# A change to a kernel

A Trainium2 kernel in Tile for eight cores. Each change is traced through the code before it is run; then its result is given, and at the end why.

## The inputs

From the reference program:

~~~python
kernel_name = 'mk_xattn_seq_d2_seqx_r8_a01c1d'
~~~

The reference program's inputs, by name, type and shape, before any split over the cores:

~~~text
x: bfloat16 [2, 512, 128]
ctx_768: bfloat16 [2, 154, 96]
L0_xattn_Wq: bfloat16 [128, 128]
L0_xattn_bq: bfloat16 [128]
L0_xattn_Wk: bfloat16 [96, 128]
L0_xattn_bk: bfloat16 [128]
L0_xattn_Wv: bfloat16 [96, 128]
L0_xattn_bv: bfloat16 [128]
L0_xattn_Wo: bfloat16 [128, 128]
L0_xattn_bo: bfloat16 [128]
L0_xattn_ln_g: bfloat16 [128]
L0_xattn_ln_b: bfloat16 [128]
L0_xattn_W1: bfloat16 [128, 512]
L0_xattn_b1: bfloat16 [512]
L0_xattn_W2: bfloat16 [512, 128]
L0_xattn_b2: bfloat16 [128]
L1_xattn_Wq1: bfloat16 [128, 1024]
L1_xattn_Wk1: bfloat16 [128, 1024]
L1_xattn_Wv1: bfloat16 [128, 1024]
L1_xattn_Wo1: bfloat16 [1024, 128]
L1_xattn_bo1: bfloat16 [128]
L1_xattn_Wq2: bfloat16 [128, 1024]
L1_xattn_Wk2: bfloat16 [96, 1024]
L1_xattn_Wv2: bfloat16 [96, 1024]
L1_xattn_Wo2: bfloat16 [1024, 128]
L1_xattn_bo2: bfloat16 [128]
L1_xattn_Wp: bfloat16 [128, 1024]
L1_xattn_bp: bfloat16 [1024]
L1_xattn_Wf: bfloat16 [512, 128]
L1_xattn_bf: bfloat16 [128]
L1_xattn_g1: bfloat16 [128]
L1_xattn_b1: bfloat16 [128]
L1_xattn_g2: bfloat16 [128]
L1_xattn_b2: bfloat16 [128]
L1_xattn_g3: bfloat16 [128]
L1_xattn_b3: bfloat16 [128]
~~~

## The kernel

This version passes the check below. Parts that the changes do not touch are left out, as marked.

~~~python
import numpy as np
import ml_dtypes
from concourse import mybir
import concourse.bass as bass
AF = mybir.ActivationFunctionType
OP = mybir.AluOpType
BF = mybir.dt.bfloat16
F32 = mybir.dt.float32
P = 128
SAFE_LO, SAFE_HI = 1e-30, 1e30
EXPSET = "natural_log_exp_and_others"
GELUSET = "gelu_and_others"
def input_shard_spec():
    return {
        "x": ("core_a", ("core_b", "hbm"), None),
        "ctx_768": ("core_a", None, None),
        "L1_xattn_Wq1": (None, ("core_a", "core_b", "hbm")),
        "L1_xattn_Wk1": (None, ("core_a", "core_b", "hbm")),
        "L1_xattn_Wq2": (None, ("core_b", "hbm")),
        "L1_xattn_Wk2": (None, ("core_b", "hbm")),
        "L1_xattn_Wv2": (None, ("core_b", "hbm")),
    }
def _consts():
    p = np.arange(P)
    bd = (p[:, None] // 32 == p[None, :] // 32).astype(np.float32)
    h = np.arange(16)
    live = (p[:, None] % 32 < 26)
    m0 = ((p[:, None] // 32 == h[None, :] // 4) & live).astype(np.float32)
    m2 = ((p[:, None] // 32 == h[None, :] % 4) & live).astype(np.float32)
    mj = ((p[:, None] // 8) % 4 == np.arange(4)[None, :]).astype(np.float32)
    hm = (p[:, None] // 8 == h[None, :]).astype(np.float32)
    return np.concatenate([bd, m0, m2, mj, hm], axis=1).astype(ml_dtypes.bfloat16)
def _ind4():
    ind4 = np.zeros((4, 4, P))
    for c in range(4):
        ind4[c, c] = 1
    return ind4.reshape(4, 512).astype(ml_dtypes.bfloat16)
def kernel(tc, ins, outs):
# ... lines 39 to 44 left out
    slot0 = nc.tensor.snap((ppid // 4) * 4)
    slotv = nc.vector.snap((nc.vector.partition_id() // 4) * 4)
    slotp = nc.gpsimd.snap((nc.gpsimd.partition_id() // 4) * 4)
    ctab = nc.inline_tensor(_consts(), name="ctab")
    itab = nc.inline_tensor(_ind4(), name="itab")
    with (
# ... lines 51 to 56 left out
        tc.psum_pool(name="po", bufs=2) as po,
        tc.psum_pool(name="pss", bufs=2) as pss,
    ):
        def after(inst, first):
            tc.add_manual_dep(inst.ins, first.ins.name,
                              mybir.DependencyInfo(mybir.DependencyClass.NoSync, mybir.DependencyReason.DATA),
                              reason="order")
        def wt(name, shape, src, eng):
            t = wp.tile(shape, BF, name=name)
            last[0] = eng.dma_start(out=t[:], in_=src)
            return t
        last = [None]
        def row(src, n=1):
            return src[:].rearrange("(a f) -> a f", a=n)
        zero = wp.tile([P, 8], BF, name="zero")
        seen = wp.tile([P, 2, 8], BF, name="seen")
        nc.vector.memset(zero[:], 0.0)
        zf = wp.tile([P, P], BF, name="zf")
        nc.vector.memset(zf[:], 0.0)
        def fill(t, n, prev):
            for _ in range(n):
                if t.dtype == BF:
                    m = nc.tensor.transpose(t, zf[:], zf[:])
                else:
                    m = nc.tensor.matmul(t, lhsT=zf[:], rhs=zf[:], start=True, stop=True)
                if prev is not None:
                    after(m, prev)
            return m
        seent = pm.tile([P, P], F32, tag="m", name="seenp")
        seenp = seent[0:1, 0:1]
        sni = nc.tensor.matmul(seenp, lhsT=zero[:, 0:1], rhs=zero[:, bass.ds(slot0, 1)], start=True, stop=True)
        ident_t = wp.tile([P, P], BF, name="ident")
        nc.vector.memset(ident_t[:], 0.0)
        idi = nc.gpsimd.affine_select(out=ident_t[:], in_=ident_t[:], compare_op=OP.not_equal, fill=1.0, base=0,
                                      pattern=[[-1, P]], channel_multiplier=1)
        ident = ident_t[:]
# ... lines 93 to 95 left out
        vc = wp.tile([P, len(vlist)], BF, name="vc")
        rows = wp.tile([1, 5, P], BF, name="rows")
        rlist = [("bo", L0), ("b2", L0), ("bo1", L1), ("bo2", L1), ("bf", L1)]
        roff = {n: i for i, (n, f) in enumerate(rlist)}
        def vload(n, f, eng):
            i = col[(n, f is L0)]
            last[0] = eng.dma_start(out=vc[:, i:i + 1], in_=f(n)[:].rearrange("(p a) -> p a", a=1))
        def rload(n, f, eng):
            last[0] = eng.dma_start(out=rows[:, roff[n], :], in_=row(f(n)))
        sp, act, gp = nc.sync, nc.scalar, nc.gpsimd
        cx = wt("cx", [77, 2, 96], ins["ctx_768"][0].rearrange("(p two) f -> p two f", two=2), sp)
        x0 = wt("x0", [P, P], ins["x"][0], act)
# ... lines 108 to 110 left out
        vload("bq", L0, act)
        tables = {"last": nc.scalar.preload_act_table_set(EXPSET)}
        after(tables["last"], last[0])
        vload("bv", L0, gp)
        after(last[0], idi)
        wv0 = wt("wv0", [96, P], L0("Wv")[:, :], sp)
        wk2 = wt("wk2", [96, 256], L1("Wk2")[:, :], sp)
        wv2 = wt("wv2", [96, 256], L1("Wv2")[:, :], sp)
        rload("bo", L0, gp)
        wo0 = wt("wo0", [P, P], L0("Wo")[:, :], gp)
        vload("ln_g", L0, gp)
        vload("ln_b", L0, gp)
        b1r = wt("b1r", [4, P], row(L0("b1"), 4), gp)
        ind4 = wt("ind4", [4, 512], itab[:, :], gp)
        rload("b2", L0, gp)
        vload("g1", L1, gp)
        vload("b1", L1, gp)
        gpl = last[0]
        wq2 = wt("wq2", [P, 256], L1("Wq2")[:, :], sp)
        wq1 = wt("wq1", [P, P], L1("Wq1")[:, :], sp)
# ... lines 131 to 133 left out
        wv1 = wt("wv1", [P, 1024], L1("Wv1")[:, :], sp)
        wo1 = wt("wo1", [P, 8, P], L1("Wo1").rearrange("(c p) f -> p c f", p=P), sp)
        rload("bo1", L1, sp)
        vload("g2", L1, sp)
# ... lines 138 to 151 left out
        ones = wp.tile([1, P], BF, name="ones")
        onesc = wp.tile([P, 1], BF, name="onesc")
        nc.vector.memset(onesc[:], 1.0)
        nc.vector.memset(ones[:], 1.0)
        eps = wp.tile([P, 1], F32, name="eps")
        nc.vector.memset(eps[:], 1e-5)
        v0m = ap.tile([P, 16, 9], BF, name="v0m")
        v0l = ap.tile([P, 16, 9], BF, name="v0l")
        vo = ap.tile([P, 16, 65], BF, name="vo")
        ctxT = ap.tile([96, 160], BF, name="ctxT")
        KM, KL, VM, VL, XW = 0, 512, 640, 900, 965
        xco = ap.tile([P, XW], BF, name="xco")
# ... lines 164 to 170 left out
        def misc(shape, dt=F32, nm="m"):
            return pm.tile(shape, dt, tag="m", name=nm)
        def rowbias(ps, n, start, stop):
            nc.tensor.matmul(ps, lhsT=ones[:, 0:ps.shape[0]], rhs=rows[:, roff[n], :], start=start, stop=stop)
        def c_(n, l0=False):
            i = col[(n, l0)]
            return vc[:, i:i + 1]
        nc.vector.tensor_copy(seen[:, 0, 0:1], zero[:, bass.ds(slotv, 1)])
        after(nc.gpsimd.tensor_copy(seen[:, 1, 0:1], zero[:, bass.ds(slotp, 1)]), gpl)
        fill(seent[:], 9, sni)
        tcx = misc([96, 2, 80], BF, nm="tcx")
        for i in range(2):
            tci = nc.tensor.transpose(tcx[:, i, 0:77], cx[:, i, :], ident[0:77, 0:77])
        nc.vector.tensor_copy(ctxT[:, 0:154].rearrange("p (a b) -> p a b", a=2), tcx[:, :, 0:77])
        tx = misc([P, P], BF, nm="tx")
        fill(tx[:], 2, tci)
        txi = nc.tensor.transpose(tx[:], x0[:], ident)
        xT = ap.tile([P, P], BF, name="xT")
        xti = nc.vector.tensor_copy(xT[:], tx[:])
        ctxl4 = ap.tile([96, 4, 32], BF, name="ctxl4")
        ctxL = ctxl4[:].rearrange("p a b -> p (a b)")
        kpl = po.tile([P, P], F32, tag="o", name="kpl")
        kpm = po.tile([P, P], F32, tag="o", name="kpm")
# ... lines 194 to 197 left out
        qps = [pss.tile([P, P], F32, tag="s", name="qps") for _ in range(2)]
# ... lines 199 to 201 left out
        k0m = ap.tile([P, P], BF, name="k0m")
        k0l = ap.tile([P, P], BF, name="k0l")
        bqm = ap.tile([P, 1], F32, name="bqm")
        mjf = ap.tile([P, 1], F32, name="mjf")
# ... lines 206 to 210 left out
        after(bqi, mji)
        nc.scalar.copy(k0m[:], kpm[:])
        qb = [ap.tile([P, 3, P], BF, name="qb0"), ap.tile([P, 1, P], BF, name="qb1")]
        qbi = nc.vector.scalar_tensor_tensor(qb[0][:], in0=qps[0][:].unsqueeze(1).broadcast_to([P, 3, P]), scalar=c_("bq", True),
# ... lines 215 to 217 left out
        el = ap.tile([P, 512], BF, name="el")
        e0 = ap.tile([P, 4, 512], BF, name="e0")
        sl = po.tile([P, 4, P], F32, tag="o", name="sl")
# ... lines 221 to 225 left out
        for gq in range(2):
            s = pss.tile([P, 2, 4, P], F32, tag="s", name="s")
            for b in range(2):
                for u in range(2):
                    g = gq * 2 + u
                    s0i = nc.tensor.matmul(s[:, u, part[b], :], lhsT=k0m[32 * g:32 * g + 32, :], rhs=qb[b][32 * g:32 * g + 32, :, :],
                                     start=True, stop=True, tile_position=(32 * g, 0))
            tables["last"] = nc.scalar.activation(e0[:, 2 * gq:2 * gq + 2, :].rearrange("p u f -> p (u f)"),
                                                  s[:].rearrange("p u b f -> p (u b f)"), AF.Exp, scale=sc0)
        for t, v in ((ctxl4[:], ctxT[:, 128:160].unsqueeze(1).broadcast_to([96, 4, 32])), (v0l[:, :, 8:9], m0.unsqueeze(2))):
            after(nc.vector.tensor_copy(t, v), qbi)
        vps = misc([P, 2, P], nm="vps")
        nc.tensor.matmul(vps[:, 0, :], lhsT=ctxT[:, 0:128], rhs=wv0[:], start=True, stop=True)
        nc.tensor.matmul(vps[:, 1, :], lhsT=ctxL, rhs=wv0[:], start=True, stop=True)
# ... lines 240 to 242 left out
        k2 = ap.tile([P, 2, 160], BF, name="k2")
        t = misc([P, 2, 160], nm="k2ps")
        for i in range(2):
            after(nc.tensor.matmul(t[:, i, :], lhsT=wk2[:, i * P:(i + 1) * P], rhs=ctxT[:], start=True, stop=True), s0i)
# ... lines 247 to 254 left out
        wT = ap.tile([P, 4, P], BF, name="wT")
        def wturn(a, ws, pe=None, dve=None):
            t = misc([P, 2, P], BF, nm="wTp")
            for i, w in enumerate(ws):
                tr = nc.tensor.transpose(t[:, i, :], w, ident)
                if pe is not None:
                    after(tr, pe)
            ev = nc.vector.tensor_copy(wT[:, a:a + 2, :], t[:])
            if dve is not None:
                after(ev, dve)
        wturn(2, (wq2[:, 0:P], wq2[:, P:2 * P]))
        identf = wp.tile([P, P], F32, name="identf")
        after(nc.vector.tensor_copy(identf[:], ident), qbi)
        o0 = po.tile([P, 16, 9], F32, tag="o", name="o0")
        first = None
        for j in range(4):
            mm = nc.tensor.matmul(o0[:, j::4, :], lhsT=el[:, j * P:(j + 1) * P], rhs=v0l[:, j::4, :],
                                  start=(j == 0), stop=False, skip_group_check=True)
            if j == 0:
                first = mm
            else:
                after(mm, first)
        for h in range(16):
            g, j = h // 4, h % 4
            o0i = nc.tensor.matmul(o0[:, h, :], lhsT=e0[:, g, j * P:(j + 1) * P], rhs=v0m[:, h, :],
                             start=False, stop=(h == 15), skip_group_check=True)
        rall = ap.tile([P, 48, 1], F32, name="rall")
        r0 = rall[:, 0:16]
        nc.vector.reciprocal(r0, o0[:, :, 8:9])
        a0 = ap.tile([P, P], BF, name="a0")
        nc.vector.tensor_tensor(a0[:].rearrange("p (h d) -> p h d", h=16), o0[:, :, 0:8],
                                r0.broadcast_to([P, 16, 8]), op=OP.mult)
        ta = misc([P, P], BF, nm="ta")
        fill(ta[:], 8, o0i)
        tai = nc.tensor.transpose(ta[:], a0[:], ident)
        aT = ap.tile([P, P], BF, name="aT")
        ati = nc.vector.tensor_scalar(aT[:], ta[:], scalar1=c_("bv", True), scalar2=None, op0=OP.add)
        ops = po.tile([P, P], F32, tag="o", name="ops")
        rowbias(ops[:], "bo", True, False)
        opi = nc.tensor.matmul(ops[:], lhsT=aT[:], rhs=wo0[:], start=False, stop=True)
        wturn(0, (wq1[:], wk1[:]), tai, ati)
        hti, mvi, hni, tpi = [None], [None], [None], [None]
        def layernorm_T(src, gname, bname, l0, tag, then_gelu, keep=None, mid=None, tp=None):
            st = dp.tile([P, 6], F32, name="st", tag="st")
            mv = dp.tile([P, 2], F32, name="mv", tag="mv")
            nc.vector.bn_stats(st[:], src)
            mvi[0] = nc.vector.bn_aggr(mv[:], st[:])
            lv = dp.tile([P, 1], F32, name="lv", tag="lv")
            rs = dp.tile([P, 1], F32, name="rs", tag="rs")
            ln = nc.scalar.activation(lv[:], mv[:, 1:2], AF.Ln, bias=eps[:])
            ex = nc.scalar.activation(rs[:], lv[:], AF.Exp, scale=-0.5)
            if tables:
                after(ln, tables["last"])
                tables["last"] = ex
                if then_gelu:
                    tables["last"] = nc.scalar.preload_act_table_set(GELUSET)
                    after(tables["last"], ex)
            if keep is not None:
                after(nc.vector.tensor_copy(keep, src), mvi[0])
# ... lines 314 to 316 left out
            hn = dp.tile([P, P], BF, name="hn", tag="hn")
            hni[0] = nc.vector.tensor_scalar(hn[:], src, scalar1=mv[:, 0:1], scalar2=rs[:], op0=OP.subtract, op1=OP.mult)
            if tp is None:
                tp = misc([P, P], BF, nm="tp")
            tpi[0] = nc.tensor.transpose(tp[:], hn[:], ident)
            hT = ap.tile([P, P], BF, name="hT" + tag)
            hti[0] = nc.vector.tensor_scalar(hT[:], tp[:], scalar1=c_(gname, l0), scalar2=c_(bname, l0),
                                             op0=OP.mult, op1=OP.add)
            return hT
        hpst = [pss.tile([P, 2, P], F32, tag="s", name="hps") for _ in range(2)]
        fps = po.tile([P, P], F32, tag="o", name="fps")
        xo = ap.tile([P, P], F32, name="xo")
        fpi = [None]
        def residual0():
            after(nc.vector.tensor_tensor(xo[:], ops[:], x0[:], op=OP.add), mvi[0])
            rowbias(fps[:], "b2", True, False)
            fpi[0] = nc.tensor.matmul(fps[:], lhsT=identf[:], rhs=xo[:], start=False, stop=False)
        mps = []
        for u in range(2):
            t = misc([P, P], nm="mps")
            mpi = nc.tensor.matmul(t[:], lhsT=wT[64 * u:64 * u + 64, 0, :], rhs=wT[64 * u:64 * u + 64, 1, :],
                                   start=True, stop=True, tile_position=(64 * u, 0))
# ... lines 339 to 342 left out
        mo = ap.tile([P, 2 * P], BF, name="mo")
        for u in range(2):
            after(nc.vector.tensor_copy(mo[:, u * P:(u + 1) * P], mps[u][:]), mvi[0])
        mall = ap.tile([P, 8, 2 * P], BF, name="mall")
# ... lines 347 to 350 left out
        hg = ap.tile([P, 4, P], BF, name="hg")
        for H in range(2):
            hps = hpst[H]
            fill(hps[:, 0, :], 6 - 3 * H, fpi[0] if H else tpi[0])
            nc.tensor.matmul(hps[:], lhsT=b1r[:], rhs=ind4[:, 256 * H:256 * H + 256], start=True, stop=False)
            for c in range(2):
                k = 2 * H + c
                hmm = nc.tensor.matmul(hps[:, c, :], lhsT=w1[:, k * P:(k + 1) * P], rhs=hT[:], start=False, stop=(c == 1))
            gl = nc.scalar.activation(hg[:, 2 * H:2 * H + 2, :], hps[:], AF.Gelu)
            after(gl, tables["last"])
            tables["last"] = gl
        tables["last"] = nc.scalar.preload_act_table_set(EXPSET)
        after(tables["last"], gl)
        tp1 = misc([P, P], BF, nm="tp")
        fill(tp1[:], 5, hmm)
        for c in range(4):
            f4 = nc.tensor.matmul(fps[:], lhsT=hg[:, c, :], rhs=w2[:, c, :], start=False, stop=(c == 3))
        x1 = ap.tile([P, P], F32, name="x1")
        fill(tp1[:], 18, f4)
        xnT = layernorm_T(fps[:], "g1", "b1", False, "1", False, x1[:], None, tp1)
        gT = ap.tile([P, 16, P], BF, name="gT")
        gmm = [None]
        def gproj(g):
            t = pm.tile([P, 4, P], F32, tag="m", name="gps") if g % 2 == 0 else po.tile([P, 4, P], F32, tag="o", name="gps")
            if g == 0:
                fill(t[:, 0, :], 5, tpi[0])
            for i in range(4):
                h = 4 * g + i
                gmm[0] = nc.tensor.matmul(t[:, i, :], lhsT=mall[:, h // 2, (h % 2) * P:(h % 2 + 1) * P], rhs=xnT[:],
                                          start=True, stop=True)
                if g > 1:
                    after(gmm[0], smm[0])
            if g != 1:
                nc.vector.tensor_copy(gT[:, 4 * g:4 * g + 4, :], t[:])
            else:
                nc.scalar.copy(gT[:, 4 * g:4 * g + 4, :], t[:])
        gproj(0)
        gproj(1)
        for b in range(2):
            t = pm.tile([P, 8, 64], F32, tag="m", name="vp") if b == 0 else po.tile([P, 8, 64], F32, tag="o", name="vp")
            vpi = nc.tensor.matmul(t[:], lhsT=xnT[:], rhs=wv1[:, 512 * b:512 * b + 512], start=True, stop=True)
            after(vpi, gmm[0])
            if b == 0:
                nc.vector.tensor_copy(vo[:, 0:8, 0:64], t[:])
            else:
                nc.scalar.copy(vo[:, 8:16, 0:64], t[:])
        xall = ap.tile([P, 8, P], BF, name="xall")
        va = [ap.tile([P, 8, 260], BF, name="va%d" % g) for g in range(4)]
        xca = ap.tile([P, 8, XW], BF, name="xca")
        own = [vo[:, 4 * g:4 * g + 4, :].rearrange("p a d -> p (a d)") for g in range(4)]
        xg = ap.tile([P, 8, P], BF, name="xg")
        cg = ap.tile([96, 8, 160], BF, name="cg")
        moves = [(xall, xnT[:])] + list(zip(va, own)) + [(xca, xco[:]), (xg, x0[:]), (cg, ctxT[:])]
        cct = tc.collective(replica_groups=groups, shared_outs=[m[0][:] for m in moves], sems=len(moves))
        cc = cct.__enter__()
        def send(k):
            cc.remote_dma_broadcast_einops(moves[k][0][:], moves[k][1], remote_sem=cc.sems[k], repeat="R p f -> S p R f")
        def recv_(k):
            cc.wait_inc(cc.sems[k], 16, acquire=[moves[k][0][:]])
        send(0)
        recv_(0)
        for k in range(1, 5):
            send(k)
        def xslot(c):
            return xall[:, bass.ds(slot0 + c, 1), :].rearrange("p a f -> p (a f)")
        on = ap.tile([P, 16, 64], BF, name="on")
        oT = ap.tile([P, 8, P], BF, name="oT")
        def vslot(c, g, i):
            return vx[g][:, c, 65 * i:65 * i + 65]
        pe_last = [None]
        def chain(inst):
            if pe_last[0] is not None:
                after(inst, pe_last[0])
            pe_last[0] = inst
        def norm(ops_, g, base, on):
            r = rall[:, base + 4 * g:base + 4 * g + 4]
            nc.vector.reciprocal(r, ops_[:, :, 64:65])
            nc.vector.tensor_tensor(on[:, 4 * g:4 * g + 4, :], ops_[:, :, 0:64], r.broadcast_to([P, 4, 64]), op=OP.mult)
        def turn(g, on, oT, ev, tag="m"):
            t = {"m": pm, "s": pss, "o": po}[tag].tile([P, 2, P], BF, tag=tag, name="oTp")
            for i in range(2):
                chain(nc.tensor.transpose(t[:, i, :], on[:, 4 * g + 2 * i:4 * g + 2 * i + 2, :].rearrange("p a d -> p (a d)"), ident))
            ev(oT[:, 2 * g:2 * g + 2, :], t[:])
        def proj(g, oT, wo, y):
            for i in range(2):
                k = 2 * g + i
                chain(nc.tensor.matmul(y, lhsT=oT[:, k, :], rhs=wo[:, k, :], start=False, stop=(k == 7)))
        smm = [None]
        def scores(g, cp):
            s = pss.tile([P, 2, 512], F32, tag="s", name="s")
            if smm[0] is None:
                fill(s[:, 0, 0:P], 5, vpi)
            for u in range(2):
                smm[0] = nc.tensor.matmul(s[:, u, :], lhsT=xslot(2 * cp + u),
                                 rhs=gT[:, 4 * g:4 * g + 4, :].rearrange("p a b -> p (a b)"), start=True, stop=True)
                if pe_last[0] is not None:
                    chain(smm[0])
            e = ep.tile([P, 2, 512], BF, tag="e", name="e")
            tables["last"] = nc.scalar.activation(e[:], s[:], AF.Exp, scale=0.125)
            return e
        units = [(g, cp) for g in range(4) for cp in range(2)]
# ... lines 452 to 456 left out
        for u in range(2):
            t = pm.tile([P, 2, 160], F32, tag="m", name="kk") if u else po.tile([P, 2, 160], F32, tag="o", name="kk")
            sl_ = slice(64 * u, 64 * u + 64)
            for i in range(2):
                mm = nc.tensor.matmul(t[:, i, :], lhsT=wT[sl_, 2 + i, :], rhs=k2[sl_, i, :], start=True, stop=True,
                                      tile_position=(64 * u, 0))
                after(mm, smm[0])
            for lo, hi, n in ((KM, KL, P), (KL, VM, 32)):
                off = 0 if n == P else P
                dst = xco[:, lo:hi].rearrange("p (i u s) -> p u i s", i=2, u=2)[:, u]
                nc.vector.tensor_copy(dst, t[:, :, off:off + n])
        recv_(1)
        recv_(2)
        send(5)
        recv_(3)
        recv_(4)
        recv_(5)
        send(6)
        send(7)
        recv_(6)
        recv_(7)
        cct.__exit__(None, None, None)
        vx = [ap.tile([P, 4, 260], BF, name="vx%d" % g) for g in range(4)]
        v2m = ap.tile([P, 4, 260], BF, name="v2m")
        v2l = ap.tile([P, 4, 260], BF, name="v2l")
        nc.gpsimd.tensor_copy(v2m[:], xca[:, bass.ds(slotp, 4), VM:VL])
        nc.gpsimd.tensor_tensor(v2l[:].rearrange("p c (j d) -> p c j d", d=65),
                                xca[:, bass.ds(slotp, 4), VL:XW].unsqueeze(2).broadcast_to([P, 4, 4, 65]),
                                m2[:, 0:4].unsqueeze(1).unsqueeze(3).broadcast_to([P, 4, 4, 65]), op=OP.mult)
        y1 = None
        ogs = {}
        def attend_unit(u):
            g, cp = units[u]
            if cp == 0:
                nc.vector.tensor_copy(vx[g][:], va[g][:, bass.ds(slotv, 4), :])
                ogs[g] = po.tile([P, 4, 65], F32, tag="o", name="og")
            og = ogs[g]
            for v in range(2):
                c = 2 * cp + v
                for i in range(4):
                    chain(nc.tensor.matmul(og[:, i, :], lhsT=es[u][:, v, i * P:(i + 1) * P], rhs=vslot(c, g, i),
                                           start=(c == 0 and i == 0), stop=(c == 3 and i == 3), skip_group_check=True))
            if cp == 1:
                norm(og, g, 16, on)
        es.append(scores(*units[4]))
        attend_unit(0)
        es.append(scores(*units[5]))
        attend_unit(1)
        es.append(scores(*units[6]))
        attend_unit(2)
        es.append(scores(*units[7]))
        attend_unit(3)
        y1 = misc([P, P], nm="y1")
        chain(nc.tensor.matmul(y1[:], lhsT=ones[:], rhs=rows[:, roff["bo1"], :], start=True, stop=False))
        chain(nc.tensor.matmul(y1[:], lhsT=identf[:], rhs=x1[:], start=False, stop=False))
        turn(0, on, oT, nc.vector.tensor_copy)
        attend_unit(4)
        turn(1, on, oT, nc.vector.tensor_copy)
        attend_unit(5)
        proj(0, oT, wo1, y1[:])
        attend_unit(6)
        attend_unit(7)
        proj(1, oT, wo1, y1[:])
        turn(2, on, oT, nc.scalar.copy)
        turn(3, on, oT, nc.vector.tensor_copy, "s")
        proj(2, oT, wo1, y1[:])
        proj(3, oT, wo1, y1[:])
        x2 = ap.tile([P, P], F32, name="x2")
        y2 = misc([P, P], nm="y2")
        sl2 = po.tile([P, 4, P], F32, tag="o", name="sl2")
        fill(sl2[:, 0, :], 10, pe_last[0])
        def residual2():
            chain(nc.tensor.matmul(y2[:], lhsT=ones[:], rhs=rows[:, roff["bo2"], :], start=True, stop=False))
            chain(nc.tensor.matmul(y2[:], lhsT=identf[:], rhs=x2[:], start=False, stop=False))
            fill(sl2[:, 0, :], 5, pe_last[0])
        x2T = layernorm_T(y1[:], "g2", "b2", False, "2", False, x2[:], residual2)
        on2 = ap.tile([P, 16, 64], BF, name="on2")
        oT2 = ap.tile([P, 8, P], BF, name="oT2")
        el2 = ap.tile([P, 4, P], BF, name="el2")
        def xcs(c, lo, n):
            return xca[:, bass.ds(slot0 + c, 1), lo:lo + n].rearrange("p a f -> p (a f)")
        e2 = []
        fill(sl2[:, 0, :], 5, tpi[0])
        for g in range(4):
            nc.tensor.matmul(sl2[:, g, :], lhsT=xcs(g, KL, P), rhs=x2T[:], start=True, stop=True)
        nc.scalar.activation(el2[:], sl2[:], AF.Exp, scale=0.125)
        for g in range(4):
            s = (pss, pss, po, pm)[g].tile([P, 4, P], F32, tag="ssom"[g], name="s2")
            for i in range(4):
                s2i = nc.tensor.matmul(s[:, i, :], lhsT=xcs(g, KM + i * P, P), rhs=x2T[:], start=True, stop=True)
            e = ep.tile([P, 4, P], BF, tag="e", name="e2")
            tables["last"] = nc.scalar.activation(e[:], s[:], AF.Exp, scale=0.125)
            e2.append(e)
        pe_last[0] = s2i
        def cross_unit(g):
            og = (pss, po)[g % 2].tile([P, 4, 65], F32, tag="so"[g % 2], name="og2")
            chain(nc.tensor.matmul(og[:], lhsT=el2[:, g, :], rhs=v2l[:, g, :].rearrange("p (h d) -> p h d", d=65),
                                   start=True, stop=False, skip_group_check=True))
            for i in range(4):
                chain(nc.tensor.matmul(og[:, i, :], lhsT=e2[g][:, i, :], rhs=v2m[:, g, 65 * i:65 * i + 65],
                                       start=False, stop=(i == 3), skip_group_check=True))
            norm(og, g, 32, on2)
        cross_unit(0)
        cross_unit(1)
        cross_unit(2)
        cross_unit(3)
        turn(0, on2, oT2, nc.scalar.copy)
        turn(1, on2, oT2, nc.scalar.copy, "s")
        proj(0, oT2, wo2, y2[:])
        proj(1, oT2, wo2, y2[:])
        turn(2, on2, oT2, nc.vector.tensor_copy, "o")
        turn(3, on2, oT2, nc.vector.tensor_copy)
        proj(2, oT2, wo2, y2[:])
        proj(3, oT2, wo2, y2[:])
        x3 = ap.tile([P, P], F32, name="x3")
        hst = [(pss if n < 2 else po).tile([P, 2, P], F32, tag="s" if n < 2 else "o", name="hgt") for n in range(4)]
        fill(hst[0][:, 0, :], 16, pe_last[0])
        x3T = layernorm_T(y2[:], "g3", "b3", False, "3", True, x3[:])
        ok = ap.tile([P, 48], F32, name="ok")
        ok2 = ap.tile([P, 48], F32, name="ok2")
        okp = ap.tile([P, 1], F32, name="okp")
        okall = ap.tile([P, 8], F32, name="okall")
        rf = rall[:].rearrange("p a b -> p (a b)")
        nc.gpsimd.tensor_scalar(ok[:], rf, scalar1=SAFE_LO, scalar2=None, op0=OP.is_ge)
        nc.gpsimd.tensor_scalar(ok2[:], rf, scalar1=SAFE_HI, scalar2=None, op0=OP.is_le)
        nc.gpsimd.tensor_tensor(ok2[:], ok2[:], ok[:], op=OP.mult)
        okr = nc.vector.tensor_reduce(okp[:], ok2[:], axis=mybir.AxisListType.X, op=OP.min)
        after(okr, mvi[0])
        with tc.collective(replica_groups=groups, shared_outs=[okall[:]], sems=1) as cc:
            (recv,) = cc.sems
            cc.remote_dma_broadcast_einops(okall[:].unsqueeze(2), okp[:], remote_sem=recv, repeat="R p f -> S p R f")
            cc.wait_inc(recv, 16, acquire=[okall[:]])
        hs = []
        for base in (4, 0):
            for H in range(2):
                t = hst[len(hs)]
                if len(hs) == 1:
                    fill(t[:, 0, :], 5, tpi[0])
                bm = nc.tensor.matmul(t[:], lhsT=bpr[:, base // 4, :], rhs=ind4[:, 256 * H:256 * H + 256], start=True, stop=False)
                after(bm, pe_last[0])
                hs.append(t)
        gg = ap.tile([P, 4, P], BF, name="gg")
        ag = ap.tile([P, 4, P], BF, name="ag")
        y3 = [misc([64, P], nm="y3"), misc([64, P], nm="y3")]
        x3h = ap.tile([P, 2, P], BF, name="x3h")
        after(nc.vector.tensor_copy(x3h[:, 0, :], x3[:]), hti[0])
        nc.vector.tensor_tensor(x3h[:, 1, :], x3[:], x3h[:, 0, :], op=OP.subtract)
        for n, base in ((0, 4), (2, 0), (1, 4), (3, 0)):
            for c in range(2):
                k = base + 2 * (n % 2) + c
                hmm = nc.tensor.matmul(hs[n][:, c, :], lhsT=wpp[:, k * P:(k + 1) * P], rhs=x3T[:], start=False, stop=(c == 1))
        for e in range(2):
            bm = nc.tensor.matmul(y3[e][:], lhsT=ones[:, 0:64], rhs=rows[:, roff["bf"], :], start=True, stop=False)
            if e:
                after(bm, hmm)
        for i in range(2):
            for e in range(2):
                rm = nc.tensor.matmul(y3[e][:], lhsT=ident_t[:, e::2], rhs=x3h[:, i, :], start=False, stop=False)
                after(rm, hmm)
        okb = ap.tile([P, 8], BF, name="okb")
        nc.gpsimd.tensor_copy(okb[:], okall[:])
        okps = pss.tile([1, 8], F32, tag="s", name="okps")
        okm_ = nc.tensor.matmul(okps[:], lhsT=onesc[:], rhs=okb[:], start=True, stop=True)
        after(okm_, rm)
        for H in range(2):
            h2 = slice(2 * H, 2 * H + 2)
            gl = nc.scalar.activation(gg[:, h2, :], hs[H][:], AF.Gelu)
            after(gl, tables["last"])
            agi = nc.vector.tensor_tensor(ag[:, h2, :], hs[2 + H][:], gg[:, h2, :], op=OP.mult)
            for e in range(2):
                for c in (2 * H, 2 * H + 1):
                    ymm = nc.tensor.matmul(y3[e][:], lhsT=ag[:, c, e::2], rhs=wf[:, c, :], start=False, stop=(c == 3))
                    after(ymm, okm_ if H else rm)
        oki = ap.tile([1, 8], mybir.dt.int32, name="oki")
        okm = ap.tile([1, 1], mybir.dt.int32, name="okm")
        after(nc.vector.tensor_copy(oki[:], okps[:]), agi)
        nc.vector.tensor_reduce(okm[:], oki[:], axis=mybir.AxisListType.X, op=OP.min)
        okv = nc.values_load(okm[0:1, 0:1], min_val=0, max_val=128)
        xf = ap.tile([64, 2 * P], BF, name="xf")
        xfi = nc.vector.tensor_copy(xf[:, 0:P], y3[0][:])
        nc.scalar.copy(xf[:, P:2 * P], y3[1][:])
        every = ap.tile([64, 8, 2 * P], BF, name="every")
        with tc.collective(replica_groups=groups, shared_outs=[every[:]], sems=1) as cc:
            (recv,) = cc.sems
            cc.remote_dma_broadcast_einops(every[:], xf[:], remote_sem=recv, repeat="R p f -> S p R f")
            cc.wait_inc(recv, 16, acquire=[every[:]])
        nc.sync.dma_start(out=out.rearrange("b (r q e) f -> q (b r) (e f)", q=64, e=2), in_=every[:])
        def fallback():
            ds = bass.ds
            X = mybir.AxisListType.X
            def ft(shape, name, dt=BF):
                return fp.tile(shape, dt, tag=name, name=name)
            def transposed(src, name, rows_=P, cols=P):
                t = misc([cols, rows_], BF, nm="ftp")
                nc.tensor.transpose(t[:], src, ident)
                o = ft([cols, rows_], name)
                nc.vector.tensor_copy(o[:], t[:])
                return o
            def mm_sb(lhsT, rhs, m, n, name):
                t = misc([m, n], nm="fmm")
                nc.tensor.matmul(t[:], lhsT=lhsT, rhs=rhs, start=True, stop=True)
                o = ft([m, n], name)
                nc.vector.tensor_copy(o[:], t[:])
                return o
            def attend(qT, kT, scale, dst, vals, d):
                n = kT.shape[-1]
                s = misc([P, n], nm="fs")
                nc.tensor.matmul(s[:], lhsT=qT, rhs=kT, start=True, stop=True)
                mx = ft([P, 1], "fmx", F32)
                nm = ft([P, 1], "fnm", F32)
                sm = ft([P, 1], "fsm", F32)
                rc = ft([P, 1], "frc", F32)
                nc.vector.tensor_reduce(mx[:], s[:], axis=X, op=OP.max)
                nc.vector.tensor_scalar(nm[:], mx[:], scalar1=-scale, scalar2=None, op0=OP.mult)
                p = ft([P, n], "fp%d" % n)
                nc.scalar.activation(p[:], s[:], AF.Exp, bias=nm[:], scale=scale, accum_out=sm[:])
                nc.vector.reciprocal(rc[:], sm[:])
                parts = [transposed(p[:, a:min(a + P, n)], "fpT%d" % (a + n), cols=min(P, n - a)) for a in range(0, n, P)]
                o = po.tile([P, d], F32, tag="o", name="fo")
                for i, (pt, v) in enumerate(zip(parts, vals)):
                    nc.tensor.matmul(o[:], lhsT=pt[:], rhs=v, start=(i == 0), stop=(i == len(vals) - 1))
                nc.vector.tensor_scalar(dst, o[:], scalar1=rc[:], scalar2=None, op0=OP.mult)
            def out_proj(onat, w, bias, res, name):
                y = po.tile([P, P], F32, tag="o", name="fy")
                rowbias(y[:], bias, True, False)
                for k in range(8):
                    oT_ = transposed(onat[:, k * P:(k + 1) * P], "foT")
                    nc.tensor.matmul(y[:], lhsT=oT_[:], rhs=w[:, k, :], start=False, stop=(k == 7))
                o = ft([P, P], name, F32)
                nc.vector.tensor_tensor(o[:], y[:], res, op=OP.add)
                return o
            tables.clear()
            x1g = ap.tile([P, 8, P], F32, name="x1g")
            xng = ap.tile([P, 8, P], BF, name="xng")
            fout = ap.tile([P, 8, P], BF, name="fout")
            with tc.For_i(0, 8, 1) as i:
                xs = ft([P, P], "fxs")
                nc.vector.tensor_copy(xs[:], xg[:, ds(i, 1), :].rearrange("p a f -> p (a f)"))
                cT = ft([96, 160], "fcT")
                nc.vector.tensor_copy(cT[:], cg[:, ds(i, 1), :].rearrange("p a f -> p (a f)"))
                xT_ = transposed(xs[:], "fxT")
                t = misc([P, P], nm="fq")
                nc.tensor.matmul(t[:], lhsT=wq0[:], rhs=xT_[:], start=True, stop=True)
                qT = ft([P, P], "fqT")
# ... lines 701 to 705 left out
                with tc.For_i(0, 16, 1) as h:
                    qm = ft([P, P], "fqm")
                    nc.vector.tensor_tensor(qm[:], qT[:], hm[:, ds(h, 1)].broadcast_to([P, P]), op=OP.mult)
                    oh = ft([P, 8], "foh")
                    vh = ft([P, 8], "fvh")
                    vl = ft([26, 8], "fvl")
                    nc.vector.tensor_copy(vh[:], vM[:, ds(h * 8, 8)])
                    nc.vector.tensor_copy(vl[:], vL[:, ds(h * 8, 8)])
                    attend(qm[:], kT[:], float(8 ** -0.5), oh[:], [vh[:], vl[:]], 8)
                    nc.vector.tensor_copy(an[:, ds(h * 8, 8)], oh[:])
                t = misc([P, P], BF, nm="fta")
                nc.tensor.transpose(t[:], an[:], ident)
                aT_ = ft([P, P], "faT")
                nc.vector.tensor_scalar(aT_[:], t[:], scalar1=c_("bv", True), scalar2=None, op0=OP.add)
                ops_ = po.tile([P, P], F32, tag="o", name="fops")
# ... lines 721 to 725 left out
                hp = pss.tile([P, 4, P], F32, tag="s", name="fhp")
# ... lines 727 to 731 left out
                f_ = po.tile([P, P], F32, tag="o", name="ff")
# ... lines 733 to 737 left out
                nc.vector.tensor_tensor(xr[:], f_[:], l0o[:], op=OP.add)
                nc.vector.tensor_copy(x1g[:, ds(i, 1), :].rearrange("p a f -> p (a f)"), xr[:])
                xn_ = layernorm_T(xr[:], "g1", "b1", False, "f", False)
                nc.vector.tensor_copy(xng[:, ds(i, 1), :].rearrange("p a f -> p (a f)"), xn_[:])
            with tc.For_i(0, 8, 4) as b0:
                xb = ft([P, 4, P], "fxb")
                nc.vector.tensor_copy(xb[:], xng[:, ds(b0, 4), :])
                with tc.For_i(0, 4, 1) as j:
                    xi = ft([P, P], "fxi", F32)
                    nc.vector.tensor_copy(xi[:], x1g[:, ds(b0 + j, 1), :].rearrange("p a f -> p (a f)"))
                    xq = ft([P, P], "fxq")
                    nc.vector.tensor_copy(xq[:], xb[:, ds(j, 1), :].rearrange("p a f -> p (a f)"))
                    onat = ft([P, 1024], "fon")
                    xbf = xb[:].rearrange("p a f -> p (a f)")
                    with tc.For_i(0, 16, 1) as h:
                        whs = ft([P, 64], "fwh")
                        mh = ft([P, P], "fmh")
                        nc.vector.tensor_copy(whs[:], wv1[:, ds(h * 64, 64)])
                        nc.vector.tensor_copy(mh[:], mall[:].rearrange("p r f -> p (r f)")[:, ds(h * P, P)])
                        qT = mm_sb(mh[:], xq[:], P, P, "fqh")
                        vs = [mm_sb(xb[:, c, :], whs[:], P, 64, "fvh%d" % c) for c in range(4)]
                        oh = ft([P, 64], "foh2")
                        attend(qT[:], xbf, 0.125, oh[:], [v[:] for v in vs], 64)
                        nc.vector.tensor_copy(onat[:, ds(h * 64, 64)], oh[:])
                    xb2 = out_proj(onat, wo1, "bo1", xi[:], "fx2")
                    xq = layernorm_T(xb2[:], "g2", "b2", False, "f", False)
# ... lines 764 to 780 left out
                    for base in (4, 0):
                        t = pss.tile([P, 4, P], F32, tag="s", name="fhp")
# ... lines 783 to 791 left out
                    y = po.tile([P, P], F32, tag="o", name="fy3")
# ... lines 793 to 802 left out
~~~

## The check

Each version is built for the chip and then run in the instruction-level simulator with its race detector on. The run must end, and the outputs must be finite and agree with the reference within bounds. A version can fail by a data race, a semaphore race, a deadlock, NaN or inf, wrong values, a read of memory that it has not written, or a refusal by the build. The simulator fills memory that was never written with NaN and refuses most reads of bytes that still belong to an earlier tile. Tile gives a tile its slot at its first write; tiles of one tag take their slots in the order in which the code first writes them, while other ready work may be reordered; a deadlock over slots is found when the kernel is built.

## Change 1, to the kernel above

~~~diff
--- before.py
+++ after.py
@@ -117,6 +117,7 @@
         wk2 = wt("wk2", [96, 256], L1("Wk2")[:, :], sp)
         wv2 = wt("wv2", [96, 256], L1("Wv2")[:, :], sp)
         rload("bo", L0, gp)
+        after(last[0], idi)
         wo0 = wt("wo0", [P, P], L0("Wo")[:, :], gp)
         vload("ln_g", L0, gp)
         vload("ln_b", L0, gp)
@@ -381,7 +382,9 @@
                 if g > 1:
                     after(gmm[0], smm[0])
             if g != 1:
-                nc.vector.tensor_copy(gT[:, 4 * g:4 * g + 4, :], t[:])
+                gci = nc.vector.tensor_copy(gT[:, 4 * g:4 * g + 4, :], t[:])
+                if g == 3:
+                    after(gci, vxi[0])
             else:
                 nc.scalar.copy(gT[:, 4 * g:4 * g + 4, :], t[:])
         gproj(0)
@@ -401,6 +404,10 @@
         xg = ap.tile([P, 8, P], BF, name="xg")
         cg = ap.tile([96, 8, 160], BF, name="cg")
         moves = [(xall, xnT[:])] + list(zip(va, own)) + [(xca, xco[:]), (xg, x0[:]), (cg, ctxT[:])]
+        vx = [ap.tile([P, 4, 260], BF, name="vx%d" % g) for g in range(4)]
+        vxi = [None]
+        def take(g):
+            vxi[0] = nc.vector.tensor_copy(vx[g][:], va[g][:, bass.ds(slotv, 4), :])
         cct = tc.collective(replica_groups=groups, shared_outs=[m[0][:] for m in moves], sems=len(moves))
         cc = cct.__enter__()
         def send(k):
@@ -411,6 +418,8 @@
         recv_(0)
         for k in range(1, 5):
             send(k)
+        recv_(1)
+        take(0)
         def xslot(c):
             return xall[:, bass.ds(slot0 + c, 1), :].rearrange("p a f -> p (a f)")
         on = ap.tile([P, 16, 64], BF, name="on")
@@ -465,9 +474,8 @@
                 off = 0 if n == P else P
                 dst = xco[:, lo:hi].rearrange("p (i u s) -> p u i s", i=2, u=2)[:, u]
                 nc.vector.tensor_copy(dst, t[:, :, off:off + n])
-        recv_(1)
+        send(5)
         recv_(2)
-        send(5)
         recv_(3)
         recv_(4)
         recv_(5)
@@ -476,7 +484,6 @@
         recv_(6)
         recv_(7)
         cct.__exit__(None, None, None)
-        vx = [ap.tile([P, 4, 260], BF, name="vx%d" % g) for g in range(4)]
         v2m = ap.tile([P, 4, 260], BF, name="v2m")
         v2l = ap.tile([P, 4, 260], BF, name="v2l")
         nc.gpsimd.tensor_copy(v2m[:], xca[:, bass.ds(slotp, 4), VM:VL])
@@ -488,7 +495,8 @@
         def attend_unit(u):
             g, cp = units[u]
             if cp == 0:
-                nc.vector.tensor_copy(vx[g][:], va[g][:, bass.ds(slotv, 4), :])
+                if g:
+                    take(g)
                 ogs[g] = po.tile([P, 4, 65], F32, tag="o", name="og")
             og = ogs[g]
             for v in range(2):
@@ -506,20 +514,20 @@
         attend_unit(2)
         es.append(scores(*units[7]))
         attend_unit(3)
+        turn(0, on, oT, nc.vector.tensor_copy)
+        attend_unit(4)
+        attend_unit(5)
         y1 = misc([P, P], nm="y1")
         chain(nc.tensor.matmul(y1[:], lhsT=ones[:], rhs=rows[:, roff["bo1"], :], start=True, stop=False))
         chain(nc.tensor.matmul(y1[:], lhsT=identf[:], rhs=x1[:], start=False, stop=False))
-        turn(0, on, oT, nc.vector.tensor_copy)
-        attend_unit(4)
-        turn(1, on, oT, nc.vector.tensor_copy)
-        attend_unit(5)
         proj(0, oT, wo1, y1[:])
         attend_unit(6)
+        turn(1, on, oT, nc.vector.tensor_copy)
+        proj(1, oT, wo1, y1[:])
         attend_unit(7)
-        proj(1, oT, wo1, y1[:])
         turn(2, on, oT, nc.scalar.copy)
+        proj(2, oT, wo1, y1[:])
         turn(3, on, oT, nc.vector.tensor_copy, "s")
-        proj(2, oT, wo1, y1[:])
         proj(3, oT, wo1, y1[:])
         x2 = ap.tile([P, P], F32, name="x2")
         y2 = misc([P, P], nm="y2")
@@ -540,14 +548,17 @@
         for g in range(4):
             nc.tensor.matmul(sl2[:, g, :], lhsT=xcs(g, KL, P), rhs=x2T[:], start=True, stop=True)
         nc.scalar.activation(el2[:], sl2[:], AF.Exp, scale=0.125)
-        for g in range(4):
+        def cross_scores(g):
             s = (pss, pss, po, pm)[g].tile([P, 4, P], F32, tag="ssom"[g], name="s2")
             for i in range(4):
-                s2i = nc.tensor.matmul(s[:, i, :], lhsT=xcs(g, KM + i * P, P), rhs=x2T[:], start=True, stop=True)
+                mm = nc.tensor.matmul(s[:, i, :], lhsT=xcs(g, KM + i * P, P), rhs=x2T[:], start=True, stop=True)
+                if g:
+                    chain(mm)
+                else:
+                    pe_last[0] = mm
             e = ep.tile([P, 4, P], BF, tag="e", name="e2")
             tables["last"] = nc.scalar.activation(e[:], s[:], AF.Exp, scale=0.125)
             e2.append(e)
-        pe_last[0] = s2i
         def cross_unit(g):
             og = (pss, po)[g % 2].tile([P, 4, 65], F32, tag="so"[g % 2], name="og2")
             chain(nc.tensor.matmul(og[:], lhsT=el2[:, g, :], rhs=v2l[:, g, :].rearrange("p (h d) -> p h d", d=65),
@@ -556,15 +567,15 @@
                 chain(nc.tensor.matmul(og[:, i, :], lhsT=e2[g][:, i, :], rhs=v2m[:, g, 65 * i:65 * i + 65],
                                        start=False, stop=(i == 3), skip_group_check=True))
             norm(og, g, 32, on2)
-        cross_unit(0)
-        cross_unit(1)
-        cross_unit(2)
-        cross_unit(3)
+        for g in range(4):
+            cross_scores(g)
+        for g in range(4):
+            cross_unit(g)
         turn(0, on2, oT2, nc.scalar.copy)
         turn(1, on2, oT2, nc.scalar.copy, "s")
         proj(0, oT2, wo2, y2[:])
+        turn(2, on2, oT2, nc.scalar.copy, "o")
         proj(1, oT2, wo2, y2[:])
-        turn(2, on2, oT2, nc.vector.tensor_copy, "o")
         turn(3, on2, oT2, nc.vector.tensor_copy)
         proj(2, oT2, wo2, y2[:])
         proj(3, oT2, wo2, y2[:])
@@ -597,14 +608,20 @@
                 hs.append(t)
         gg = ap.tile([P, 4, P], BF, name="gg")
         ag = ap.tile([P, 4, P], BF, name="ag")
+        okb = ap.tile([P, 8], BF, name="okb")
+        nc.gpsimd.tensor_copy(okb[:], okall[:])
+        okps = misc([1, 8], nm="okps")
+        okm_ = nc.tensor.matmul(okps[:], lhsT=onesc[:], rhs=okb[:], start=True, stop=True)
+        after(okm_, tpi[0])
         y3 = [misc([64, P], nm="y3"), misc([64, P], nm="y3")]
         x3h = ap.tile([P, 2, P], BF, name="x3h")
         after(nc.vector.tensor_copy(x3h[:, 0, :], x3[:]), hti[0])
-        nc.vector.tensor_tensor(x3h[:, 1, :], x3[:], x3h[:, 0, :], op=OP.subtract)
+        x3i = nc.vector.tensor_tensor(x3h[:, 1, :], x3[:], x3h[:, 0, :], op=OP.subtract)
         for n, base in ((0, 4), (2, 0), (1, 4), (3, 0)):
             for c in range(2):
                 k = base + 2 * (n % 2) + c
                 hmm = nc.tensor.matmul(hs[n][:, c, :], lhsT=wpp[:, k * P:(k + 1) * P], rhs=x3T[:], start=False, stop=(c == 1))
+                after(hmm, okm_)
         for e in range(2):
             bm = nc.tensor.matmul(y3[e][:], lhsT=ones[:, 0:64], rhs=rows[:, roff["bf"], :], start=True, stop=False)
             if e:
@@ -613,11 +630,11 @@
             for e in range(2):
                 rm = nc.tensor.matmul(y3[e][:], lhsT=ident_t[:, e::2], rhs=x3h[:, i, :], start=False, stop=False)
                 after(rm, hmm)
-        okb = ap.tile([P, 8], BF, name="okb")
-        nc.gpsimd.tensor_copy(okb[:], okall[:])
-        okps = pss.tile([1, 8], F32, tag="s", name="okps")
-        okm_ = nc.tensor.matmul(okps[:], lhsT=onesc[:], rhs=okb[:], start=True, stop=True)
-        after(okm_, rm)
+        oki = ap.tile([1, 8], mybir.dt.int32, name="oki")
+        okm = ap.tile([1, 1], mybir.dt.int32, name="okm")
+        after(nc.vector.tensor_copy(oki[:], okps[:]), x3i)
+        nc.vector.tensor_reduce(okm[:], oki[:], axis=mybir.AxisListType.X, op=OP.min)
+        okv = nc.values_load(okm[0:1, 0:1], min_val=0, max_val=128)
         for H in range(2):
             h2 = slice(2 * H, 2 * H + 2)
             gl = nc.scalar.activation(gg[:, h2, :], hs[H][:], AF.Gelu)
@@ -626,12 +643,7 @@
             for e in range(2):
                 for c in (2 * H, 2 * H + 1):
                     ymm = nc.tensor.matmul(y3[e][:], lhsT=ag[:, c, e::2], rhs=wf[:, c, :], start=False, stop=(c == 3))
-                    after(ymm, okm_ if H else rm)
-        oki = ap.tile([1, 8], mybir.dt.int32, name="oki")
-        okm = ap.tile([1, 1], mybir.dt.int32, name="okm")
-        after(nc.vector.tensor_copy(oki[:], okps[:]), agi)
-        nc.vector.tensor_reduce(okm[:], oki[:], axis=mybir.AxisListType.X, op=OP.min)
-        okv = nc.values_load(okm[0:1, 0:1], min_val=0, max_val=128)
+                    after(ymm, rm)
         xf = ap.tile([64, 2 * P], BF, name="xf")
         xfi = nc.vector.tensor_copy(xf[:, 0:P], y3[0][:])
         nc.scalar.copy(xf[:, P:2 * P], y3[1][:])
~~~

### Trace

1. The hunks in order.
   - `rload("bo", L0, gp)` gets a NoSync edge from `idi`.
   - `gproj`: the g=3 copy into `gT` gets an edge from `vxi[0]`.
   - `vx` moves ahead of the collective's opening, where `vxi` and `take` are added.
   - `recv_(1); take(0)` now follows the sends 1 to 4.
   - `send(5)` precedes `recv_(2)`, and the old `recv_(1)` goes.
   - `attend_unit` calls `take(g)` only for g>0.
   - In layer 1, `turn`, `proj` and `y1` are reordered (tag "m").
   - `cross_scores` replaces the loop and chains its matmuls.
   - On the second output, `turn(2)` moves ahead of `proj(1)` and is evacuated by ScalarE.
   - `okps` moves from tag "s" to tag "m", ahead of `y3`; `oki`, `okm` and `values_load` move up. `hmm` gets an edge from `okm_`, and every `ymm` edge now comes from `rm`.

2. Edge on `rload`. `last[0]` there is the gpsimd DMA, and `idi` is the earlier `nc.gpsimd.affine_select`. Both are on gpsimd and `idi` needs only a memset, so no cycle forms.

3. Is `vxi` bound when `gproj` reads it? `gproj(0)` and `gproj(1)` run before `vxi = [None]`, but the read sits under `if g == 3`. `gproj(3)` is called in left-out lines. Its body does `after(gmm[0], smm[0])`, and `smm` is created after `take(0)` in the text and set in `scores`, so that call must come later. `vxi[0]` then holds the VectorE copy. `gci` is also VectorE, so the edge stays on one queue.

4. Does the early `take(0)` read landed data? `send(1)` broadcasts `own[0]` into `va[0]`. `recv_(1)` runs `cc.wait_inc(cc.sems[1], 16, acquire=[va[0]])`, and the copy from `va[0][:, bass.ds(slotv, 4), :]` follows it. The acquire makes the wait an access of `va[0]`, so the read depends on it. `xall` is already used this way: `recv_(0)`, then `xslot` reads inside the open collective. The Trainium skill's DMA page says only the full 16 means that all data has landed; the wait asks for 16, and each k has its own semaphore. Each semaphore is still waited on once: `recv_(1)` was moved, not doubled.

5. Can cores block each other? Every core writes sends 0 to 4 before `recv_(1)`. `send(1)` needs `vo[:, 0:4, :]`, copied from `vp` of b=0, and nothing in that chain needs `take(0)`. `send(5)` needs `xco`, written by VectorE copies from `kk`, which follow `smm`, which needs only `xall` and `gT`. If those copies queue behind `take(0)`, that waits for the peers' `send(1)`, which is independent of `xco`. `recv_(5)` still follows `send(5)`. `gci` waits on `take(0)`, and no peer's `send(1)` waits on `gci`. The wait graph has no loop.

6. Who writes `vx[g]` before `vslot` reads it? For g=0 it is `take(0)`; for g=1, 2, 3 it is `take(g)` at cp=0 of units 2, 4 and 6, after `recv_(2)` to `recv_(4)`. All four are `ap` tiles of unchanged shape, [128,4,260], so the space is unchanged.

7. Tag "m" in layer 1. Its `bufs` is left out. PSUM has 8 banks of 2 KiB; `pss` takes 2 x 4 KiB, four banks, and `po` two, so "m" has at most two slots; two are taken, A and B. After `kk`, `turn(0)` takes A, `y1` B, and `turn(1)` takes A once `turn(0)` has been copied to `oT`. `turn(2)` takes A again, and `turn(3)` uses "s". `y2` takes A, and `tp` takes B after `y1` has been read. Does a chained transpose wait on something behind it? `turn(1)` needs the VectorE copy of `turn(0)`, whose inputs come earlier in the chain. No loop.

8. Data order of the projections. `turn(0)` reads `on[:, 0:4]`, normalised at unit 1. `proj(0)` reads `oT[:, 0:2]`. `turn(1)` follows unit 3's norm. `turn(2)` follows unit 5, and `turn(3)` unit 7. The `y1` group is opened with `start=True` by the `bo1` bias, then the x1 matmul, then k=0..7 with stop at 7. The interleaved starts of `og` and of the transposes hit other tiles, thus other banks, so the skill's PSUM warning about clearing an open group's bits does not apply. Tag "o" takes ogs 0, 1, 2, 3; `og` 2 waits for norm 0, and `og` 3 for norm 1, which come after units 1 and 3.

9. `cross_scores`. g=0 sets `pe_last[0]` to its fourth matmul, and g=1..3 chain. The tags stay s, s, o, m in the same writing order, and all four calls precede every `cross_unit`. The `e` tiles therefore keep their order and lifetimes. In "o" the order is `sl2`, `s2` (g=2), `og2` 1, `og2` 3, then `turn(2)`, which needs `og2` 1 released by its norm. The chain places that earlier. `nc.scalar.copy` may read PSUM and write `oT2` in SBUF.

10. `okps` in "m". `y2` holds A, and `tp` of the third norm holds B. `okps` takes A after `y2` is read by the norm (or B after `tp`), `y3[0]` the other, and `y3[1]` the slot of `okps` once `oki` has read it. Does that copy depend on `y3`? `oki` is after `x3i`, which needs `x3` and `hti`; neither touches `y3`. `okm_` needs `okb`, from `okall` after `wait_inc`; the check values come from `rall` on gpsimd and `okr`. The `hmm` matmuls wait for `okm_`, `bm` for e=1 waits for `hmm` and the release. Acyclic. layernorm_T is partly left out, but its printed `tpi`, `mvi` and `hti` precede all of these.

11. Does moving `okps` expose a stale or shared bank? It is one start/stop matmul of [128,1] by [128,8] into [1,8], fully written before `oki` reads it. The four `hs` groups lie in "s" and "o", so the start of `okps` cannot clear their bits. With `okps` out of "s", nothing waits for `hst[0]` any more.

12. `values_load` now precedes the Gelu. `okm` is the minimum of `oki`, written by VectorE just before. Engines that load it wait for `okm`, which needs no Gelu, `ymm` or `xf`. Tile's queue order between the matmuls into one tile keeps the bias and residual of both `y3` ahead of the stop, and `ag` feeds `ymm` by data.

13. Weighing: no step leaves an unordered access or a slot cycle. The riskiest new access is `take(0)` reading remotely written `va[0]` inside the open collective; `acquire=[moves[k][0][:]]` on the wait of 16 closes it. Next is `y3[1]` reusing the slot of `okps`, closed by the read in `oki`. The forecast is a pass, with some doubt left by the unseen lines.

Verdict before the run: it passes the check (chance of passing: 82 in 100).

### Result

The version passed the check.

## Why change 1 passed

A near version deadlocked:

~~~text
concourse.bass_interp.DeadlockException: Deadlock detected!
Tile okps_894 (needed by I-895, InstMatmult from kernel.py::618) is waiting for a slot of tag 's' of pool 'pss' (bufs=2); all of that tag's slots are held by hgt_828, hgt_829.
If the tiles on a line above must be live at the same time, raise bufs= for their tag or give some of them another tag.
Core 0, ins I-896, InstMatmult from kernel.py::623 deadlocked waiting for instruction I-895, InstMatmult from kernel.py::618 to start in instruction I-896
Core 0, ins I-897, InstMatmult from kernel.py::623 deadlocked waiting for instruction I-895, InstMatmult from kernel.py::618 to start in instruction I-897
[cut]
~~~

From that version to this one:

~~~diff
--- before.py
+++ after.py
@@ -609,13 +609,13 @@
         gg = ap.tile([P, 4, P], BF, name="gg")
         ag = ap.tile([P, 4, P], BF, name="ag")
+        okb = ap.tile([P, 8], BF, name="okb")
+        nc.gpsimd.tensor_copy(okb[:], okall[:])
+        okps = misc([1, 8], nm="okps")
+        okm_ = nc.tensor.matmul(okps[:], lhsT=onesc[:], rhs=okb[:], start=True, stop=True)
+        after(okm_, tpi[0])
         y3 = [misc([64, P], nm="y3"), misc([64, P], nm="y3")]
         x3h = ap.tile([P, 2, P], BF, name="x3h")
         after(nc.vector.tensor_copy(x3h[:, 0, :], x3[:]), hti[0])
         x3i = nc.vector.tensor_tensor(x3h[:, 1, :], x3[:], x3h[:, 0, :], op=OP.subtract)
-        okb = ap.tile([P, 8], BF, name="okb")
-        nc.gpsimd.tensor_copy(okb[:], okall[:])
-        okps = pss.tile([1, 8], F32, tag="s", name="okps")
-        okm_ = nc.tensor.matmul(okps[:], lhsT=onesc[:], rhs=okb[:], start=True, stop=True)
-        after(okm_, tpi[0])
         for n, base in ((0, 4), (2, 0), (1, 4), (3, 0)):
             for c in range(2):
~~~

It holds because `okps` takes a slot that becomes free without any `hmm` matmul. The place where it could most easily have broken is the new edge `after(hmm, okm_)`.

In the near version the line was `okps = pss.tile([1, 8], F32, tag="s", name="okps")`. Tag "s" has `bufs=2`, and the message says that both slots are held by `hgt_828` and `hgt_829`, evidently `hst[0]` and `hst[1]`. Those are released only after `AF.Gelu` has read `hs[0]` and `hs[1]`, which needs their `hmm` matmuls. Each of these waits for `okm_`, the matmul that needs the slot. Counted from the header of the hunk, line 618 is `okm_` and line 623 is the `hmm` matmul, so I-896 and I-897 are two of those `hmm` matmuls waiting for `okm_`.

The passing line is `okps = misc([1, 8], nm="okps")`, before `y3`. Tag "m" there is held by `y2` and the norm's `tp`, whose readers do not need `hmm`. `y3[1]` can later reuse a slot because `oki` reads `okps` after `x3i`, which does not touch `y3`.

In the starting kernel `okps` was also in tag "s", but no `hmm` waited for `okm_`: the edge was `after(okm_, rm)`, and the first Gelu could free a slot.

The rule, a tile waits for a slot of its tag, is in the message. The deadlock yields no program, so nothing reaches a chip.

The trace in hindsight. The forecast was right. Step 10 decided it: it gives `okps` a slot freed by the readers of `y2` or `tp` and checks that `oki` does not need `y3`. It did not spell out the tag "s" cycle that `after(hmm, okm_)` would have made.

False step: 11, "nothing waits for `hst[0]` any more". The first Gelu waits for the matmuls into it, and the fallback's `fhp` also uses tag "s".

Step 5 is incomplete: the printed `kk` copies fill `xco` columns 0 to 639 only; columns 640 to 964 come from left-out lines. Step 3 places `gproj(3)` by inference, and step 7's order of `y2` and `tp` rests on left-out lines of `layernorm_T`. Step 4's conclusion holds, but its 16 is not the skill page's count for one DMA: each of the eight senders adds 2 to the semaphore, and `cc.wait_inc` only declares that count, for which the later read of `va[0]` waits. The pass settles the doubt about `take(0)` in the simulator and the one about the slot order at the build.

To carry over. When an edge makes matmuls wait for a new matmul, check that the new matmul's PSUM slot is not held by tiles whose release needs those same matmuls.
